# A change to a kernel

A Trainium2 kernel in raw Bass. Each change is traced through the code before it is run; then its result is given, and at the end why.

## The inputs

The reference program's inputs, by name, type and shape:

~~~text
x: float32 [4, 256, 256]
itok_BxS_13_99985: int32 [4, 256]
ctx_2048: float32 [4, 256, 256]
L0_attn_W_in: float32 [1344, 256]
L0_attn_conv_w: float32 [768, 4]
L0_attn_dt_bias: float32 [64]
L0_attn_A_log: float32 [64]
L0_attn_D: float32 [64]
L0_attn_norm_w: float32 [512]
L0_attn_W_out: float32 [256, 512]
L0_ffn_conv_w: float32 [256, 2]
L0_ffn_Wq: float32 [256, 128]
L0_ffn_Wk: float32 [256, 128]
L0_ffn_Wv: float32 [256, 256]
L0_ffn_Wg: float32 [256, 256]
L0_ffn_router_w: float32 [16, 16, 2]
L0_ffn_Wout: float32 [256, 256]
~~~

## The kernel

This version passes the check below. Parts that the changes do not touch are left out, as marked.

~~~python
from contextlib import ExitStack
import concourse.bass as bass
from concourse import mybir
ALU = mybir.AluOpType
ACT = mybir.ActivationFunctionType
F32 = mybir.dt.float32
I32 = mybir.dt.int32
BF16 = mybir.dt.bfloat16
AX_X = mybir.AxisListType.X
P = 128
B, L, D = 4, 256, 256
C = L // P
KD = D // P
HID, H, PH, N = 512, 64, 8, 128
# ... lines 15 to 20 left out
QH, QK, QV = 16, 8, 16
DK, DV = 128, 256
PAIR_AT = [sum(B - d for d in range(lag)) for lag in range(B)]
# ... lines 24 to 33 left out
USES = [NL, NL + 1]
NU = sum(USES)
SUMMED = [n - NL + 1 for n in USES]
NTERM = NU + C
def shape_constants():
# ... lines 39 to 42 left out
    for s, (lv, i) in enumerate(SRC):
# ... lines 44 to 47 left out
    for lv, (par, blk) in enumerate(LEVELS):
# ... lines 49 to 54 left out
    inv_freq = (1.0 / np.float32(10000.0) ** (np.arange(0, QK, 2, dtype=np.float32) / np.float32(QK))).astype(np.float32)
    ang = np.arange(B, dtype=np.float32)[:, None] * inv_freq[None, :]
    cos, sin = np.cos(ang), np.sin(ang)
    rot = np.zeros((P, C, B, 2, QK), np.float32)
    rot[:, :, :, 0] = np.concatenate([cos, cos], 1)
    rot[:, :, :, 1] = np.concatenate([-sin, sin], 1)
    sign = np.ones((P, 1), np.float32)
    sign[P // 2:] = -1.0
    return {"decay_masks": decay.reshape(P, -1), "cb_masks": cb.reshape(P, -1), "ident": ident,
            "rot": rot.reshape(P, -1), "sign": sign}
def decoder_layer(nc, t, out):
    ctx = ExitStack()
    with ctx:
        def sb(name, shape, dt=F32):
            return ctx.enter_context(nc.sbuf_tensor(name, shape, dt))
        def sem(name):
            return ctx.enter_context(nc.semaphore(name))
        PS = ctx.enter_context(nc.psum_tensor("PS", [P, 8, 512], F32))
        x_all = sb("x_all", [P, C * B, D])
        w_out = sb("w_out", [P, MZ, D])
        conv_w = sb("conv_w", [P, MX, 4])
        norm_w = sb("norm_w", [P, MZ])
        d_bc = sb("d_bc", [P, H])
        dt_bias = sb("dt_bias", [P, 1])
        a_log = sb("a_log", [P, 1])
        sign = sb("sign", [P, 1])
        ident = sb("ident_sb", [P, P])
        decay_m = sb("decay_m", [P, NSLOT + 1, P])
        cb_m = sb("cb_m", [P, NL, P])
        ctxw = sb("ctxw", [P, E, KD, D])
# ... lines 85 to 90 stand in the diff
        st = sb("st", [P, B * C, 6])
        mv = sb("mv", [P, B * C, 2])
        ve = sb("ve", [P, B * C])
        rs = sb("rs", [P, B * C])
        mhalf = sb("mhalf", [P, B * C])
        eps_col = sb("eps_col", [P, 1])
        ones = sb("ones", [P, 1])
        avec = sb("avec", [P, 1])
        zT_all = sb("zT_all", [P, MZ, B * L])
        xs_all = sb("xs_all", [P, B * C, HID])
        cb_all = sb("cb_all", [P, B, C + 1, P])
        dtok_all = sb("dtok_all", [P, B * C, P])
        ARENA = 28100
        arena = sb("arena", [P, ARENA])
        def places(region, at, *shapes):
            views = []
            for shape in shapes:
                size = 1
                for n in shape:
                    size *= n
                assert at + size <= region.shape[1]
                v = region[:, at:at + size]
                names = "abcde"[:len(shape)]
                if len(shape) > 1:
                    v = v.rearrange(f"p ({' '.join(names)}) -> p {' '.join(names)}",
                                    **dict(zip(names[1:], shape[1:])))
                views.append(v)
                at += size
            return views
        hT_all, acc, xc, dt_raw, sp1, sp2 = places(
            arena, 0, (KD, B * L), (MX, L), (MX, L), (B * L,), (B * L,), (B * L,))
        ex_all, src = places(arena, 0, (B, NSLOT, C, H), (C, NS, HID))
        CHUNKS = B * NSLOT * C * H + C * NS * HID
        cbm, junk, xsd, srcx, coefd, yzT, sq, cbd, ms, rms, term = places(
            arena, CHUNKS, (C, NL + 1, P), (C, P), (C, HID), (HID,), (C, H), (C, MZ, P), (C, MZ, P),
            (C,), (C,), (C,), (NTERM, HID))
        h_sb, ids_f, ge_f, w_in = places(arena, CHUNKS, (2, C, D), (B * L,), (3, B * L // 2), (KD, WIN))
# ... lines 128 to 142 stand in the diff
        def before(b, per, k):
            return per * b + k
        sems = {}
        def counted(name, per):
            sems[name] = (sem(name), per)
            return sems[name][0]
        in_x = [sem(f"in_x{c}") for c in range(C)]
        in_ident, in_dt, in_w1, in_small, in_const, in_ids, in_late = (sem(n) for n in
            ("in_ident", "in_dt", "in_w1", "in_small", "in_const", "in_ids", "in_late"))
# ... lines 152 to 205 left out
        x2_ready = counted("x2_ready", 1)
        set3 = sem("set3")
        ln3 = counted("ln3", 5)
        rs3_ready = counted("rs3_ready", 1)
        pm_far_ready = counted("pm_far_ready", 1)
        h3_ready = counted("h3_ready", 1)
        h3T_ps = counted("h3T_ps", 1)
        h3T_sb = counted("h3T_sb", 1)
        conv3 = counted("conv3", 2)
# ... lines 215 to 223 stand in the diff
        oc_ready, osq_ready, ocg_ready, hvar_ready, dev_ready, og_ready = (sem(n) for n in
            ("oc_ready", "osq_ready", "ocg_ready", "hvar_ready", "dev_ready", "og_ready"))
        ogT_ps, ogT_sb, o3_ps, out_ready = (sem(n) for n in ("ogT_ps", "ogT_sb", "o3_ps", "out_ready"))
# ... lines 227 to 232 stand in the diff
            body(0, first=True, last=False)
            with eng.Fori(1, B - 1) as b:
                body(b, first=False, last=False)
            body(B - 1, first=False, last=True)
        def tok(ap, b):
            return ap[..., bass.ts(b, L)]
        def heads(ap):
            return ap.rearrange("p (h d) -> p h d", d=PH)
        def over_head(ap):
            return ap.unsqueeze(2).broadcast_to([P, H, PH])
# ... lines 243 to 249 left out
        def terms(c):
            at = sum(USES[:c]) + c
            return [*range(at, at + USES[c] + 1)]
        block = ctx.enter_context(nc.Block())
        @block.sync
        def _(sp):
# ... lines 256 to 269 left out
            sp.dma_start(decay_m[:, :, :], t["decay_masks"].rearrange("p (s j) -> p s j", j=P)).then_inc(in_const, 16)
            sp.dma_start(cb_m[:, :, :], t["cb_masks"].rearrange("p (s j) -> p s j", j=P)).then_inc(in_const, 16)
# ... lines 272 to 275 left out
            sp.dma_start(w3[:, :, :], t["w3"].rearrange("(k p) n -> p k n", p=P)).then_inc(in_late, 16)
            sp.dma_start(conv3_w[:, :, :], t["conv3_w"].rearrange("(k p) w -> p k w", p=P)).then_inc(in_late, 16)
            sp.dma_start(rw[:, :, :, :], t["router_w"].partition_broadcast(P)).then_inc(in_late, 16)
            sp.dma_start(w_out3[:, :, :], t["w_out3"].rearrange("(k p) n -> p k n", p=P)).then_inc(in_late, 16)
            sp.dma_start(rot[:, :, :, :], t["rot"].rearrange("p (i s d) -> p i s d", i=C * B, s=2)).then_inc(in_late, 16)
            for c in range(C):
                for i in range(2):
                    sp.wait_ge(out_ready, 2 * c + i + 1)
                    slots = slice(c * B + 2 * i, c * B + 2 * i + 2)
# ... lines 285 to 288 left out
        def _(pe):
            for name in ("hT_ps", "xbc_ps", "z_ps", "tok_ps", "ex_ps", "p_ps", "yT_ps", "o1_ps",
                         "h2T_ps", "s_ps", "y2_ps", "h3T_ps", "pr_ps"):
                pe.sem_inc(*sems[name])
            pe.wait_ge(in_ident, 16)
            with pe.Fori(0, B // 2) as pair:
                for i in range(2):
                    pe.wait_ge(hT_sb, before(pair, 2, i + 1))
# ... lines 297 to 310 left out
            def xbc_product(b):
                for q in range(MX // 2):
                    pe.wait_ge(taps, before(b, 18, 6 * q + 6))
# ... lines 314 to 319 left out
            def z_product(b):
                pe.wait_ge(z_sb, before(b, 1, 1))
# ... lines 322 to 326 left out
            def by_token(b):
                pe.wait_ge(tok_sb, before(b, 3, 3))
# ... lines 329 to 353 left out
            def exponents(b):
                pe.wait_ge(ex_sb, before(b, 2, 2))
# ... lines 356 to 365 left out
            def product(b, c, u, lv):
                if u < 2:
                    pe.wait_ge(p_taken, before(b, NU, NU - 1 + u))
# ... lines 369 to 386 left out
            def sum_terms(b, c):
                pe.wait_ge(p_taken, after(b, NU, sum(USES[:c + 1])))
                pe.wait_ge(summed, after(b, sum(SUMMED), sum(SUMMED[:c + 1])))
                pe.wait_ge(yz_ready, after(b, C, c) if c else before(b, C, C))
# ... lines 391 to 399 left out
            def project(b, c):
                pe.wait_ge(yz_ready, after(b, C, c + 1))
                pe.wait_ge(x1_ready, after(b, C, c) if c else before(b, C, C))
# ... lines 403 to 409 left out
            def expert_transpose(j):
                pe.wait_ge(hm_ready, before(j, 1, 1))
# ... lines 412 to 417 left out
            def chunks(b, first, last):
                for c in range(C):
# ... lines 420 to 422 left out
                    for j, lv in enumerate(levels_of(c)):
                        product(b, c, sum(USES[:c]) + j, lv)
                        if not (first and c == 0) and j == 1:
                            sum_terms(*gate)
                        if c == 0 and j == 1 and not last:
                            exponents(b + 1)
                        if not (first and c == 0):
# ... lines 430 to 433 left out
                        if last and c and j == 1:
                            pe.wait_ge(ex_sb, after(B - 1, 2, 2))
                            expert_transpose(0)
            pe.wait_ge(in_const, 32)
# ... lines 438 to 446 left out
            def up(b, m):
                pe.wait_ge(hm_ready, after(b, 1, 1))
                pe.wait_ge(p_ready, before(b, 1, 1))
# ... lines 450 to 455 left out
            def down(b):
                pe.wait_ge(pm_ready, after(b, 1, 1))
                pe.wait_ge(pm_far_ready, after(b, 1, 1))
                pe.wait_ge(x2_ready, before(b, 1, 1))
# ... lines 460 to 465 left out
            def retention_transpose(b):
                pe.wait_ge(h3T_sb, before(b, 1, 1))
                pe.wait_ge(h3_ready, after(b, 1, 1))
                for c in range(2):
                    for k in range(KD):
                        mm = pe.transpose(PS[:, 3, (c * KD + k) * P:(c * KD + k + 1) * P],
                                          h3[:, c, k * P:(k + 1) * P], ident[:, :])
                mm.then_inc(h3T_ps, 1)
# ... lines 474 to 482 stand in the diff
                for c in range(2):
                    for k in range(KD):
                        mm = pe.matmul(PS[:, 6, c * DV:(c + 1) * DV], xc3[:, c, k, :],
                                       w3[:, k, 2 * DK + DV:], start=(k == 0), stop=(k == KD - 1))
                mm.then_inc(pr_ps, 1)
            def experts(b, first, last):
                up(b, 0)
                if first:
# ... lines 491 to 494 left out
                if not first:
                    queries_values(b - 1)
                    if not last:
                        output_gates(b - 1)
                if not last:
                    expert_transpose(b + 1)
                if first:
# ... lines 502 to 504 left out
                if last:
                    output_gates(b - 1)
            passes(pe, experts)
            retention_transpose(B - 1)
# ... lines 509 to 514 stand in the diff
                    if c:
                        pe.wait_ge(ogT_sb, i + 1)
                    for b in range(2):
                        for k in range(KD):
                            col = (b * KD + k) * P
                            mm = pe.transpose(PS[:, i, col:col + P],
                                              og[:, c, 2 * i * DV + col:2 * i * DV + col + P], ident[:, :])
                    mm.then_inc(ogT_ps, 1)
                if c:
                    pe.wait_ge(pr_sb, after(B - 1, 3, 3))
# ... lines 525 to 532 left out
        def _(act):
            for name in ("hT_sb", "tap3", "z_sb", "xc_ready", "tok_sb", "ex_sb", "sq_ready", "diag_sum", "seam_ready",
                         "sg_ready", "h3T_sb", "xc3_ready", "pr_sb"):
# ... lines 536 to 538 left out
            with act.Fori(0, B // 2) as pair:
                for i in range(2):
                    act.wait_ge(hT_ps, after(pair, 2, i + 1))
                    act.wait_ge(in_ident, 16)
                    act.activation(hT_all[:, :, bass.ds((2 * pair + i) * L, L)],
# ... lines 544 to 556 left out
            def copy_by_token(b):
                for c in range(C):
                    act.wait_ge(tok_ps, after(b, 3, c + 1))
                    act.wait_ge(in_w1, 32)
                    act.activation(xs_all[:, b * C + c, :], PS[:, 7 - c, :], ACT.Copy).then_inc(tok_sb, 1)
# ... lines 562 to 565 left out
            def in_projection(b, first, last):
                for q in range(MX // 2):
                    act.wait_ge(xbc_ps, after(b, 3, q + 1))
                    act.wait_ge(xc_ready, before(b, 3, q + 1))
                    for m in range(2):
                        ins = act.activation(acc[:, 2 * q + m, :], PS[:, 2 + q, m * L:(m + 1) * L], ACT.Identity,
                                             scale=conv_w[:, 2 * q + m, 3:4])
                    ins.then_inc(tap3, 1)
# ... lines 574 to 579 left out
                act.wait_ge(tok_ps, before(b, 3, 3))
# ... lines 581 to 599 left out
            def squares(b, c):
                act.wait_ge(o1_ps, before(b, C, c + 1))
                act.wait_ge(yz_ready, after(b, C, c + 1))
                act.activation(sq[:, c, :, :], yzT[:, c, :, :], ACT.Square).then_inc(sq_ready, 1)
            def seam_copy(b):
                act.wait_ge(p_taken, before(b, NU, USES[0] + 1))
                act.wait_ge(in_w1, 32)
                act.activation(cbm[:, 1, NL, :], cb_all[:, b, C, :], ACT.Copy).then_inc(seam_ready, 1)
            def diagonal(b, c):
                act.wait_ge(coef_ready, before(b, C, c + 1))
                act.wait_ge(diag_ready, after(b, C, c + 1))
                act.activation(junk[:, c, :], junk[:, c, :], ACT.Copy, accum_out=cbd[:, c:c + 1]).then_inc(diag_sum, 1)
            def chunks(b, first, last):
                seam_copy(b)
                if not first:
                    squares(b - 1, 1)
                if not last:
# ... lines 617 to 619 left out
                if not last:
# ... lines 621 to 627 left out
            def expert_silu(b):
                act.wait_ge(p_ready, before(b, 1, 1))
# ... lines 630 to 632 left out
            def retention_silu(j):
                act.wait_ge(pr_ps, before(j, 2, 2))
                act.wait_ge(conv3, after(j, 2, 2))
                act.activation(xc3[:, :, :, :], cacc[:, :, :, :], ACT.Silu).then_inc(xc3_ready, 1)
                act.wait_ge(in_late, 96)
                act.activation(h3_prev[:, prev_slot(j) + 1, :, :],
                               PS[:, 3, KD * P:].rearrange("p (k t) -> p k t", k=KD), ACT.Copy).then_inc(h3T_sb, 1)
            def retention_parts(j):
                act.wait_ge(rot_ready, before(j, 2, 2))
                act.wait_ge(pr_ps, after(j, 2, 1))
                act.activation(qk[:, :, 0:DK], PS[:, 4:6, 0:DK], ACT.Silu)
                act.activation(qk[:, :, DK:2 * DK], PS[:, 4:6, DK:2 * DK], ACT.Copy).then_inc(pr_sb, 1)
                act.activation(v_all[:, bass.ds(2 * j, 2), :], PS[:, 4:6, 2 * DK:2 * DK + DV], ACT.Copy)\
                   .then_inc(pr_sb, 1)
                act.wait_ge(pr_ps, after(j, 2, 2))
# ... lines 648 to 660 stand in the diff
                    act.activation(ogT[:, c, 2 * i:2 * i + 2, :, :].rearrange("p b k t -> p (b k t)"), PS[:, i, :],
                                   ACT.Copy).then_inc(ogT_sb, 1)
            def head_deviations(c):
                act.wait_ge(hvar_ready, c + 1)
                act.activation(dev[:, c, :], var[:, c, :], ACT.Sqrt, scale=1.0 / QV, bias=eps_col[:, :])\
                   .then_inc(dev_ready, 1)
            def experts(b, first, last):
                if not first:
                    retention_silu(b - 1)
                expert_silu(b)
                if last:
                    scores(0)
                if not first:
# ... lines 674 to 680 left out
            scores(1)
            copy_ogT(0)
            head_squares(1)
            head_deviations(1)
            copy_ogT(1)
# ... lines 686 to 692 stand in the diff
            pool.wait_ge(var_ready, 1)
            pool.wait_ge(pool_setup, 1)
            pool.tensor_tensor(rs[:, :], ve[:, :], mhalf[:, :], ALU.pow).then_inc(rstd_ready, 1)
            pool.wait_ge(in_ids, 32)
            per = VOCAB // E
# ... lines 698 to 700 left out
            pool.tensor_scalar(mask[:, 0, :], ge[:, 0, :], -1.0, 1.0, ALU.mult, ALU.add)
            for i in range(1, E - 1):
                pool.tensor_tensor(mask[:, i, :], ge[:, i - 1, :], ge[:, i, :], ALU.subtract)
            pool.tensor_copy(mask[:, E - 1, :], ge[:, E - 2, :]).then_inc(masks_ready, 1)
            pool.wait_ge(masks_ready, 1)
            pool.wait_ge(in_const, 32)
            pool.wait_ge(tok_sb, after(0, 3, 3))
            def masked_products(b, c):
                pool.wait_ge(p_taken, before(b, NU, sum(USES[:c + 1])))
                pool.wait_ge(diag_sum, before(b, C, c + 1))
                pool.wait_ge(in_const, 32)
                pool.tensor_tensor(cbm[:, c, 0:NL:NL - 1, :], cb_m[:, 0:NL:NL - 1, :],
                                   cb_all[:, b, c, :].unsqueeze(1).broadcast_to([P, 2, P]), ALU.mult)
                for lv in range(1, NL - 1):
                    four = dict(i=4, r=LEVELS[lv][1])
                    ins = pool.tensor_tensor(cbm[:, c, lv, :].rearrange("p (i q r) -> p i q r", **four),
                                             cb_m[:, lv, :].rearrange("p (i q r) -> p i q r", **four),
                                             by_block(cb_all[:, b, c, :], lv), ALU.mult)
                ins.then_inc(cbm_ready, 1)
                pool.tensor_tensor(junk[:, c, :], cb_all[:, b, c, :], ident[:, :], ALU.mult).then_inc(diag_ready, 1)
            def first_sources(b, c):
                pool.wait_ge(ex_sb, after(b, 2, 1))
                pool.wait_ge(xsd_ready, after(b, C, c + 1))
                pool.wait_ge(in_const, 32)
                for s in range(BY_POOL):
                    ins = pool.tensor_tensor(heads(src[:, c, s, :]), heads(xsd[:, c, :]),
                                             over_head(ex_all[:, b, s, c, :]), ALU.mult)
                    if s in (2, BY_POOL - 1):
                        ins.then_inc(src0_ready, 1)
            def add_term(b, c, j):
                own, n = terms(c)[0], sum(SUMMED[:c]) + j
# ... lines 732 to 736 left out
                pool.tensor_tensor(term[:, own, :], term[:, own, :], term[:, terms(c)[1 + j], :], ALU.add)\
# ... lines 738 to 744 left out
            def chunks(b, first, last):
                for c in range(C):
                    behind = (b, 0) if c else (b - 1, 1)
                    ahead = (b + 1, 0) if c else (b, 1)
                    if not (last and c):
                        masked_products(*ahead)
                    add_term(b, c, 0)
                    if not (last and c):
                        first_sources(*ahead)
                    if last and c == 0:
# ... lines 755 to 757 left out
                    if not (first and c == 0):
# ... lines 759 to 765 left out
            def retention_rstd(j):
                pool.wait_ge(ln3, after(j, 5, 5))
                pool.tensor_tensor(rs3[:, :], ve3[:, :], mhalf[:, 0:2], ALU.pow).then_inc(rs3_ready, 1)
            def mask_products(j):
                pool.wait_ge(y2_ps, before(j, 1, 1))
                pool.wait_ge(p_ready, after(j, 1, 1))
                pool.wait_ge(in_const, 32)
                for e in range(E // 2, E):
# ... lines 774 to 803 stand in the diff
                    pool.tensor_tensor(pv[:, c, at * DV:(at + n) * DV].rearrange("p (h d) -> p h d", d=QV),
                                       v_all[:, c * B:c * B + n, :].rearrange("p b (h d) -> p (b h) d", d=QV),
                                       wl[:, c, at * QH:(at + n) * QH].unsqueeze(2).broadcast_to([P, n * QH, QV]),
                                       ALU.mult).then_inc(pv_pool, 1)
                pool.wait_ge(pv_pool, 2 * (c + 1))
                far, near = PAIR_AT[B - 1] * DV, (PAIR_AT[B - 2] + 1) * DV
                pool.tensor_tensor(pv[:, c, near:near + DV], pv[:, c, near:near + DV], pv[:, c, far:far + DV], ALU.add)\
# ... lines 811 to 820 stand in the diff
                if not first:
                    retention_rstd(b - 1)
                if last:
                    own_position(0)
                mask_products(b)
                if first:
# ... lines 827 to 839 stand in the diff
        @block.vector
# ... lines 841 to 847 stand in the diff
                dve.wait_ge(in_x[i // B], 16)
                dve.bn_stats(st[:, i, :], x_all[:, i, :]).then_inc(v_setup, 1)
            for i in range(B * C):
                dve.wait_ge(v_setup, i + 1)
                ins = dve.bn_aggr(mv[:, i, :], st[:, i, :])
            ins.then_inc(v_setup, 1)
            dve.wait_ge(v_setup, B * C + 1)
            dve.tensor_scalar(ve[:, :], mv[:, :, 1], EPS, None, ALU.add).then_inc(var_ready, 1)
            dve.wait_ge(rstd_ready, 1)
            with dve.Fori(0, B // 2) as pair:
                for i in range(2):
                    dve.wait_ge(hT_ps, before(pair, 2, i + 1))
                    for c in range(C):
                        x = 2 * pair + (i + c * B)
                        ins = dve.tensor_scalar(h_sb[:, i, c, :], x_all[:, x, :], mv[:, x, 0:1], rs[:, bass.ds(x, 1)],
                                                ALU.subtract, ALU.mult)
                    ins.then_inc(h_ready, 1)
            dve.wait_ge(in_dt, 64)
            for i in range(2):
                dve.wait_ge(dt_ps, i + 1)
                dve.wait_ge(sp_act, i + 1)
                dve.tensor_scalar(dt_raw[:, i * 2 * L:(i + 1) * 2 * L], PS[:, i, :], dt_bias[:, :], 0.0,
                                  ALU.add, ALU.max).then_inc(sp_dve, 1)
# ... lines 871 to 873 left out
            dve.tensor_tensor(dt_raw[:, :], dt_raw[:, :], sp1[:, :], ALU.add).then_inc(sp_dve, 1)
# ... lines 875 to 877 left out
            with dve.Fori(0, B) as b:
                for q in range(MX // 2):
                    dve.wait_ge(tap3, after(b, 3, q + 1))
                    for tap in range(1, 4):
                        for m in range(2):
# ... lines 883 to 885 left out
                            dve.scalar_tensor_tensor(acc[:, 2 * q + m, tap:], PS[:, 2 + q, m * L:(m + 1) * L - tap],
                                                     conv_w[:, 2 * q + m, 3 - tap:4 - tap], acc[:, 2 * q + m, tap:],
                                                     ALU.mult, ALU.add).then_inc(taps, 1)
            dve.wait_ge(in_small, 48)
            for m in range(MZ):
                ins = dve.tensor_scalar(w_out[:, m, :], w_out[:, m, :], norm_w[:, m:m + 1], None, ALU.mult)
            ins.then_inc(w_out_ready, 1)
            dve.wait_ge(masks_ready, 1)
            dve.wait_ge(dtok_sb, 1)
            def dt_xs(b, c):
                i = b * C + c
                dve.wait_ge(src0_ready, before(b, 4, 2 * c + 2))
                dve.tensor_tensor(heads(xsd[:, c, :]), heads(xs_all[:, i, :]), over_head(dtok_all[:, i, 0:H]),
                                  ALU.mult).then_inc(xsd_ready, 1)
            def decayed(b, c, slots):
                dve.wait_ge(xsd_ready, after(b, C, c + 1))
                dve.wait_ge(ex_sb, after(b, 2, 2 if slots[-1] >= EARLY else 1))
                for s in slots:
                    ins = dve.tensor_tensor(heads(src[:, c, s, :]), heads(xsd[:, c, :]),
                                            over_head(ex_all[:, b, s, c, :]), ALU.mult)
                    if s == NS - 1:
                        ins.then_inc(src1_ready, 1)
# ... lines 908 to 912 left out
            def own_factor(b, c):
                dve.wait_ge(diag_sum, after(b, C, c + 1))
                dve.scalar_tensor_tensor(coefd[:, c, :], dtok_all[:, b * C + c, 0:H], cbd[:, c:c + 1], d_bc[:, :],
                                         ALU.mult, ALU.add).then_inc(coef_ready, 1)
            def own_term(b, c):
                dve.wait_ge(yT_ps, before(b, C, c + 1))
# ... lines 919 to 928 left out
            def gate(b, c):
                dve.wait_ge(o1_ps, before(b, C, c + 1))
                dve.wait_ge(yT_ps, after(b, C, c + 1))
                dve.tensor_tensor(yzT[:, c, :, :], PS[:, 6, :].rearrange("p (m t) -> p m t", m=MZ),
                                  zT_all[:, :, bass.ds((b * C + c) * P, P)], ALU.mult).then_inc(yz_ready, 1)
# ... lines 934 to 937 left out
            def residual(b, c):
                i = b + c * B
                dve.wait_ge(rms_ready, after(b, C, c + 1))
                dve.scalar_tensor_tensor(x_all[:, i, :], PS[:, 7, 0:D], rms[:, c:c + 1], x_all[:, i, :],
                                         ALU.mult, ALU.add).then_inc(x1_ready, 1)
            def statistics(b, chain, stats, moments, v_eps):
# ... lines 944 to 950 left out
                dve.tensor_tensor(v_eps[:, :], moments[:, :, 1], v_eps[:, :], ALU.add).then_inc(chain, 1)
            def normalise(b, rstd_done, moments, rstd, done, dst):
                dve.wait_ge(rstd_done, after(b, 1, 1))
                for c in range(C):
                    ins = dve.tensor_scalar(dst[:, c, :], x_all[:, b * C + c, :], moments[:, c, 0:1], rstd[:, c:c + 1],
                                            ALU.subtract, ALU.mult)
                ins.then_inc(done, 1)
            def mask_tokens(b):
                dve.wait_ge(h2T_ps, after(b, 1, 1))
                for e in range(E):
                    ins = dve.tensor_tensor(hm[:, e, :, :], PS[:, 0, :].rearrange("p (k t) -> p k t", k=KD),
                                            mask[:, e, bass.ts(b, L)].unsqueeze(1).broadcast_to([P, KD, L]), ALU.mult)
                ins.then_inc(hm_ready, 1)
            def chunks(b, first, last):
                for c in range(C):
# ... lines 966 to 968 left out
                    for j, lv in enumerate(steps):
# ... lines 970 to 975 left out
                        if not (last and c):
# ... lines 977 to 987 left out
                        if not (first and c == 0) and j == 3:
                            residual(*behind)
                        if last:
# ... lines 991 to 1002 left out
            def gate_up(b):
                dve.wait_ge(pm_far_ready, before(b, 1, 1))
# ... lines 1005 to 1007 left out
                dve.wait_ge(y2_ps, before(b, 1, 1))
                dve.wait_ge(p_ready, after(b, 1, 1))
                for e in range(E // 2):
                    ins = dve.tensor_tensor(pm[:, e, :, :], p[:, :, :],
                                            mask[:, e, bass.ts(b, L)].unsqueeze(1).broadcast_to([P, KD, L]), ALU.mult)
                ins.then_inc(pm_ready, 1)
            def expert_residual(b):
                dve.wait_ge(y2_ps, after(b, 1, 1))
                dve.tensor_tensor(x_all[:, bass.ts(b, C), :], PS[:, 2, :].rearrange("p (c n) -> p c n", c=C),
                                  x_all[:, bass.ts(b, C), :], ALU.add).then_inc(x2_ready, 1)
            def convolve(j):
                now = PS[:, 3, :].rearrange("p (i k t) -> p i k t", i=2, k=KD)
                dve.wait_ge(h3T_sb, before(j, 1, 1))
                dve.wait_ge(h3T_ps, after(j, 1, 1))
                for k in range(KD):
                    ins = dve.tensor_scalar(cacc[:, :, k, :], now[:, :, k, :], conv3_w[:, k, 1:2], None, ALU.mult)
                ins.then_inc(conv3, 1)
                dve.wait_ge(conv3, after(j, 2, 1))
                for i in range(2):
                    for k in range(KD):
                        prev = now[:, 0, k, :] if i else h3_prev[:, prev_slot(j), k, :]
                        ins = dve.scalar_tensor_tensor(cacc[:, i, k, :], prev, conv3_w[:, k, 0:1], cacc[:, i, k, :],
# ... lines 1030 to 1041 stand in the diff
                ins.then_inc(chain3, 1)
                dve.wait_ge(chain3, n_links[0])
            def by_head(ap, width):
                return ap.rearrange("p (h d) -> p h d", d=width)
            def by_slot(ap, width):
# ... lines 1047 to 1055 stand in the diff
                    at, n = PAIR_AT[lag], B - lag
                    dve.tensor_tensor(eq[:, c, at * QH:(at + n) * QH], ind[:, c, lag * QH:], ind[:, c, 0:n * QH],
                                      ALU.is_equal)
                link(dve.memset(cnt[:, c, :], 1.0))
                for lag in range(1, B):
                    at, n = PAIR_AT[lag], B - lag
                    link(dve.tensor_tensor(cnt[:, c, lag * QH:], cnt[:, c, lag * QH:], eq[:, c, at * QH:(at + n) * QH],
                                           ALU.add))
                link(dve.reciprocal(sc[:, c, :], cnt[:, c, :]))
                scale = float(QK) ** -0.5
                dve.wait_ge(th_ready, c + 1)
# ... lines 1067 to 1072 stand in the diff
                    ins = dve.tensor_tensor(prod[:, c, at * DK:(at + n) * DK].rearrange("p (b n) -> p b n", b=n),
                                            q_all[:, s0 + lag:s0 + B, :], k_all[:, s0:s0 + n, :], ALU.mult)
                link(ins)
                own = B * QH
                dve.tensor_reduce(wl[:, c, own:], by_head(prod[:, c, B * DK:], QK), AX_X, ALU.add)
                dve.wait_ge(prod0_ready, c + 1)
                link(dve.tensor_reduce(wl[:, c, 0:own], by_head(prod[:, c, 0:B * DK], QK), AX_X, ALU.add))
                link(dve.tensor_tensor(wl[:, c, own:], wl[:, c, own:], eq[:, c, own:], ALU.mult))
                for lag in reversed(range(B)):
                    at, n = PAIR_AT[lag], B - lag
                    ins = dve.tensor_tensor(wl[:, c, at * QH:(at + n) * QH], wl[:, c, at * QH:(at + n) * QH],
                                            sc[:, c, lag * QH:], ALU.mult)
                ins.then_inc(wl_ready, 1)
# ... lines 1086 to 1107 stand in the diff
                    dve.wait_ge(osq_ready, 2 * c + i + 1)
                    ins = dve.tensor_reduce(v[:, 2 * i * QH:(2 * i + 2) * QH], by_head(osq[:, c, two_positions(i)], QV), AX_X,
                                            ALU.add)
# ... lines 1111 to 1117 stand in the diff
                        .then_inc(og_ready, 1)
            def retention_residual(c):
                for i in range(2):
                    dve.wait_ge(o3_ps, 2 * c + i + 1)
                    rows = x_all[:, c * B + 2 * i:c * B + 2 * i + 2, :]
                    dve.tensor_tensor(rows, PS[:, OUT_BANKS[c][i], :].rearrange("p (b n) -> p b n", n=D), rows,
                                      ALU.add).then_inc(out_ready, 1)
            def experts(b, first, last):
                if first:
                    dve.wait_ge(x1_ready, after(B - 1, C, 1))
                if not last:
                    statistics(b + 1, ln2, st2, mv2, ve2)
                    normalise(b + 1, rs2_ready, mv2, rs2, h2_ready, h2)
                if not first:
                    expert_residual(b - 1)
                    dve.wait_ge(x2_ready, after(b - 1, 1, 1))
                    dve.memset(ve3[:, :], 0.0)
                    statistics(b - 1, ln3, st3, mv3, ve3)
                    normalise(b - 1, rs3_ready, mv3, rs3, h3_ready, h3)
                if not first:
                    convolve(b - 1)
                gate_up(b)
# ... lines 1140 to 1145 stand in the diff
                if first:
# ... lines 1147 to 1160 stand in the diff
            expert_residual(B - 1)
            dve.wait_ge(x2_ready, after(B - 1, 1, 1))
            statistics(B - 1, ln3, st3, mv3, ve3)
# ... lines 1164 to 1183 stand in the diff
    "norm_w": (HID,), "w_out": (HID, D), "ids": (B, L), "ctxT": (E, D, D), "w3": (D, 2 * DK + 2 * DV),
    "conv3_w": (D, 2), "router_w": (QH, QV, 2), "w_out3": (D, D),
}
def kernel(x, itok_BxS_13_99985, ctx_2048, L0_attn_W_in, L0_attn_conv_w, L0_attn_dt_bias, L0_attn_A_log, L0_attn_D,
           L0_attn_norm_w, L0_attn_W_out, L0_ffn_conv_w, L0_ffn_Wq, L0_ffn_Wk, L0_ffn_Wv, L0_ffn_Wg,
# ... lines 1189 to 1195 left out
    arrays = {
# ... lines 1197 to 1201 left out
        "w3": np.concatenate([np.asarray(w) for w in (L0_ffn_Wq, L0_ffn_Wk, L0_ffn_Wv, L0_ffn_Wg)], 1),
# ... lines 1203 to 1205 left out
    assert all(arrays[k].shape == s for k, s in _INS.items())
# ... lines 1207 to 1214 left out
~~~

## The check

Each version is built for the chip and then run in the instruction-level simulator with its race detector on. The run must end, and the outputs must be finite and agree with the reference within bounds. A version can fail by a data race, a semaphore race, a deadlock, NaN or inf, wrong values, a read of memory that it has not written, or a refusal by the build. The simulator fills memory that was never written with NaN and refuses most reads of bytes that still belong to an earlier tile.

## Change 1, to the kernel above

~~~diff
--- before.py
+++ after.py
@@ -85,6 +85,7 @@
         w3 = sb("w3", [P, KD, 2 * DK + 2 * DV])
         conv3_w = sb("conv3_w", [P, KD, 2])
         rw = sb("rw", [P, QH, QV, 2])
+        w_route = sb("w_route", [P, KD, QH])
         w_out3 = sb("w_out3", [P, KD, D])
         rot = sb("rot_sb", [P, C * B, 2, QK])
         mask = sb("mask", [P, E, B * L], BF16)
@@ -128,15 +129,15 @@
         ids = ids_f.bitcast(I32)
         ge = ge_f.bitcast(BF16)
         (h2, hm, st2, mv2, ve2, rs2, st3, mv3, ve3, rs3, q_all, k_all, v_all, g_all, delta, rwd, h3, sg, p,
-         h3_prev, cacc, xc3, qk, ra, rb, vr, prod, pv, wl, eq, ind, th, cnt, sc, mu, var, rsh, dev, osq) = places(
+         h3_prev, cacc, xc3, qk, ra, rb, wv_part, wv_mean, prod, pv, wl, eq, ind, th, cnt, sc, var, rsh, dev, osq) = places(
             arena, 0, (2, D), (E, KD, L), (2, 6), (2, 2), (2,), (2,), (2, 6), (2, 2), (2,), (2,),
             (C * B, DK), (C * B, DK), (C * B, DV), (C * B, DV), (C * B, QH), (DV,), (2, D), (KD, L), (KD, L),
-            (C * 3, KD, P), (2, KD, P), (2, KD, P), (2, 2 * DK), (2, 2 * DK), (2, 2 * DK), (2, DV),
+            (C * 3, KD, P), (2, KD, P), (2, KD, P), (2, 2 * DK), (2, 2 * DK), (2, 2 * DK), (KD, DV), (KD, QH),
             (C, NPAIR * DK), (C, NPAIR * DV), (C, NPAIR * QH), (C, NPAIR * QH), (C, B * QH), (C, B * QH),
-            (C, B * QH), (C, B * QH), (C, B * QH), (C, B * QH), (C, B * QH), (C, B * QH), (C, B * DV))
+            (C, B * QH), (C, B * QH), (C, B * QH), (C, B * QH), (C, B * QH), (C, B * DV))
         assert 2 * D + E * KD * L + 64 <= 2 * NSLOT * C * H
         pm, ogT = places(zT_all.rearrange("p m t -> p (m t)"), 0, (E, KD, L), (C, B, KD, P))
-        oc, og = places(xs_all.rearrange("p i n -> p (i n)"), 0, (C, B * DV), (C, B * DV))
+        og, = places(xs_all.rearrange("p i n -> p (i n)"), 0, (C, B * DV))
         OUT_BANKS = ((2, 7), (3, 4))
         def after(b, per, k):
             return per * (b + 1) + k
@@ -215,9 +216,10 @@
         xc3_ready = counted("xc3_ready", 1)
         pr_ps = counted("pr_ps", 2)
         pr_sb = counted("pr_sb", 3)
-        rot_parts = counted("rot_parts", 3)
+        rot_same = counted("rot_same", 1)
+        rot_cross = counted("rot_cross", 1)
         rot_ready = counted("rot_ready", 2)
-        dl_ready = counted("dl_ready", 2)
+        dl_ready = counted("dl_ready", 1)
         th_ready, prod0_ready, wl_ready, pv_pool, pv_far = (sem(n) for n in
             ("th_ready", "prod0_ready", "wl_ready", "pv_pool", "pv_far"))
         chain3 = sem("chain3")
@@ -227,6 +229,10 @@
         stored = sem("stored")
         def prev_slot(j):
             return j + (j // 2 if isinstance(j, int) else 0)
+        def by_rotated(ap):
+            return ap.rearrange("p i (h d) -> p i h d", d=QK)
+        def rotation(j, part, a, z):
+            return rot[:, bass.ds(2 * j, 2), part, a:z].unsqueeze(2).broadcast_to([P, 2, 2 * QH, z - a])
         def two_positions(i):
             return slice(2 * i * DV, (2 * i + 2) * DV)
         def passes(eng, body):
@@ -474,9 +480,15 @@
             def queries_values(b):
                 pe.wait_ge(xc3_ready, after(b, 1, 1))
                 pe.wait_ge(pr_sb, before(b, 3, 3))
+                pe.wait_ge(dl_ready, before(b, 1, 1))
+                pe.wait_ge(set3, 6)
                 for c in range(2):
                     for k in range(KD):
-                        mm = pe.matmul(PS[:, 4 + c, :], xc3[:, c, k, :], w3[:, k, 0:2 * DK + DV],
+                        pe.matmul(PS[:, 4 + c, :], xc3[:, c, k, :], w3[:, k, 0:2 * DK + DV],
+                                  start=(k == 0), stop=(k == KD - 1))
+                for c in range(2):
+                    for k in range(KD):
+                        mm = pe.matmul(PS[:, 7, c * QH:(c + 1) * QH], xc3[:, c, k, :], w_route[:, k, :],
                                        start=(k == 0), stop=(k == KD - 1))
                 mm.then_inc(pr_ps, 1)
             def output_gates(b):
@@ -509,6 +521,7 @@
             queries_values(B - 1)
             output_gates(B - 1)
             pe.wait_ge(x2_ready, after(B - 1, 1, 1))
+            pe.wait_ge(dl_ready, after(B - 1, 1, 1))
             for c in range(C):
                 for i in range(2):
                     pe.wait_ge(og_ready, 2 * c + i + 1)
@@ -648,13 +661,14 @@
                 act.activation(g_all[:, bass.ds(2 * j, 2), :], PS[:, 6, :].rearrange("p (i n) -> p i n", i=2), ACT.Silu)\
                    .then_inc(pr_sb, 1)
             def scores(c):
-                act.wait_ge(dl_ready, after(2 * c + 1, 2, 2))
+                act.wait_ge(dl_ready, after(2 * c + 1, 1, 1))
                 act.activation(th[:, c, :], delta[:, c * B:(c + 1) * B, :].rearrange("p b h -> p (b h)"), ACT.Tanh,
                                scale=0.5).then_inc(th_ready, 1)
             def head_squares(c):
                 for i in range(2):
                     act.wait_ge(oc_ready, 2 * c + i + 1)
-                    act.activation(osq[:, c, two_positions(i)], oc[:, c, two_positions(i)], ACT.Square).then_inc(osq_ready, 1)
+                    act.activation(osq[:, c, two_positions(i)], pv[:, c, two_positions(i)], ACT.Square)\
+                       .then_inc(osq_ready, 1)
             def copy_ogT(c):
                 for i in range(2):
                     act.wait_ge(ogT_ps, 2 * c + i + 1)
@@ -686,7 +700,7 @@
         @block.gpsimd
         def _(pool):
             for name in ("cbm_ready", "src0_ready", "summed", "diag_ready", "rms_ready", "rs2_ready", "rs3_ready", "pm_far_ready",
-                         "rot_parts", "rot_ready"):
+                         "rot_cross"):
                 pool.sem_inc(*sems[name])
             pool.memset(mhalf[:, :], -0.5).then_inc(pool_setup, 1)
             pool.memset(eps_col[:, :], EPS).then_inc(eps_set, 1)
@@ -774,30 +788,20 @@
                     ins = pool.tensor_tensor(pm[:, e, :, :], p[:, :, :],
                                              mask[:, e, bass.ts(j, L)].unsqueeze(1).broadcast_to([P, KD, L]), ALU.mult)
                 ins.then_inc(pm_far_ready, 1)
-            def rotate(j):
-                half = QK // 2
-                qkh, rah, rbh = (z.rearrange("p i (h d) -> p i h d", d=QK) for z in (qk, ra, rb))
-                def table(part, a, z):
-                    return rot[:, bass.ds(2 * j, 2), part, a:z].unsqueeze(2).broadcast_to([P, 2, 2 * QH, z - a])
+            def rotate_across(j):
                 pool.wait_ge(pr_sb, after(j, 3, 1))
                 pool.wait_ge(in_const, 32)
-                pool.tensor_tensor(rah, qkh, table(0, 0, QK), ALU.mult).then_inc(rot_parts, 1)
-                pool.tensor_tensor(rbh[:, :, :, 0:half], qkh[:, :, :, half:QK], table(1, 0, half),
-                                   ALU.mult).then_inc(rot_parts, 1)
-                pool.tensor_tensor(rbh[:, :, :, half:QK], qkh[:, :, :, 0:half], table(1, half, QK),
-                                   ALU.mult).then_inc(rot_parts, 1)
-                pool.wait_ge(rot_parts, after(j, 3, 3))
-                pool.wait_ge(in_const, 32)
-                pool.tensor_tensor(q_all[:, bass.ds(2 * j, 2), :], ra[:, :, 0:DK], rb[:, :, 0:DK], ALU.add)\
-                    .then_inc(rot_ready, 1)
-                pool.tensor_tensor(k_all[:, bass.ds(2 * j, 2), :], ra[:, :, DK:2 * DK], rb[:, :, DK:2 * DK], ALU.add)\
-                    .then_inc(rot_ready, 1)
+                for a, z, other in ((0, QK // 2, QK // 2), (QK // 2, QK, 0)):
+                    ins = pool.tensor_tensor(by_rotated(rb)[:, :, :, a:z],
+                                             by_rotated(qk)[:, :, :, other:other + QK // 2], rotation(j, 1, a, z), ALU.mult)
+                ins.then_inc(rot_cross, 1)
             def own_position(c):
                 pool.wait_ge(rot_ready, after(2 * c + 1, 2, 2))
                 pool.tensor_tensor(prod[:, c, 0:B * DK].rearrange("p (b n) -> p b n", b=B),
                                    q_all[:, c * B:(c + 1) * B, :], k_all[:, c * B:(c + 1) * B, :], ALU.mult)\
                     .then_inc(prod0_ready, 1)
             def far_values(c):
+                pool.wait_ge(pr_sb, after(2 * c + 1, 3, 2))
                 pool.wait_ge(wl_ready, c + 1)
                 for lag in (B - 1, B - 2):
                     at, n = PAIR_AT[lag], B - lag
@@ -811,10 +815,11 @@
                     .then_inc(pv_far, 1)
             def gated(c):
                 pool.wait_ge(pr_sb, after(2 * c + 1, 3, 3))
-                pool.wait_ge(oc_ready, 2 * c + 2)
-                pool.tensor_tensor(og[:, c, :], oc[:, c, :],
-                                   g_all[:, c * B:(c + 1) * B, :].rearrange("p b n -> p (b n)"), ALU.mult)\
-                    .then_inc(ocg_ready, 1)
+                for i in range(2):
+                    pool.wait_ge(oc_ready, 2 * c + i + 1)
+                    pool.tensor_tensor(og[:, c, two_positions(i)], pv[:, c, two_positions(i)],
+                                       g_all[:, c * B + 2 * i:c * B + 2 * i + 2, :].rearrange("p b n -> p (b n)"),
+                                       ALU.mult).then_inc(ocg_ready, 1)
             def experts(b, first, last):
                 if not last:
                     expert_rstd(b + 1)
@@ -827,13 +832,13 @@
                     inverse_rms(B - 1, 1)
                 if last:
                     far_values(0)
+                if not first:
+                    rotate_across(b - 1)
                 if last:
                     retention_rstd(B - 1)
-                if not first:
-                    rotate(b - 1)
             passes(pool, experts)
             gated(0)
-            rotate(B - 1)
+            rotate_across(B - 1)
             own_position(1)
             far_values(1)
             gated(1)
@@ -841,7 +846,7 @@
         def _(dve):
             for name in ("h_ready", "taps", "xsd_ready", "src1_ready", "srcx_ready", "coef_ready", "own_ready", "p_taken",
                          "yz_ready", "ms_ready", "x1_ready", "ln2", "h2_ready", "hm_ready", "p_ready", "pm_ready",
-                         "x2_ready", "ln3", "h3_ready", "conv3", "dl_ready"):
+                         "x2_ready", "ln3", "h3_ready", "conv3", "dl_ready", "rot_same", "rot_ready"):
                 dve.sem_inc(*sems[name])
             dve.memset(ones[:, :], 1.0)
             for i in range(B * C):
@@ -1030,12 +1035,35 @@
                                                        ALU.mult, ALU.add)
                 ins.then_inc(conv3, 1)
             def route(j):
-                dve.wait_ge(pr_sb, after(j, 3, 2))
-                dve.tensor_tensor(vr[:, :, :], v_all[:, bass.ds(2 * j, 2), :], rwd.unsqueeze(1).broadcast_to([P, 2, DV]),
-                                  ALU.mult).then_inc(dl_ready, 1)
-                dve.wait_ge(dl_ready, after(j, 2, 1))
-                dve.tensor_reduce(delta[:, bass.ds(2 * j, 2), :], vr.rearrange("p i (h d) -> p i h d", d=QV), AX_X,
-                                  ALU.add).then_inc(dl_ready, 1)
+                dve.wait_ge(pr_ps, after(j, 2, 1))
+                dve.tensor_copy(delta[:, bass.ds(2 * j, 2), :], PS[:, 7, 0:2 * QH].rearrange("p (i h) -> p i h", i=2))\
+                   .then_inc(dl_ready, 1)
+            def rotate_same(j):
+                dve.wait_ge(pr_sb, after(j, 3, 1))
+                dve.tensor_tensor(by_rotated(ra), by_rotated(qk), rotation(j, 0, 0, QK), ALU.mult).then_inc(rot_same, 1)
+            def rotated(j):
+                dve.wait_ge(rot_same, after(j, 1, 1))
+                dve.wait_ge(rot_cross, after(j, 1, 1))
+                for part, dst in enumerate((q_all, k_all)):
+                    own = slice(part * DK, (part + 1) * DK)
+                    dve.tensor_tensor(dst[:, bass.ds(2 * j, 2), :], ra[:, :, own], rb[:, :, own], ALU.add)\
+                       .then_inc(rot_ready, 1)
+            def router_and_values():
+                wv = w3[:, :, 2 * DK:2 * DK + DV]
+                dve.tensor_tensor(rwd.rearrange("p (h d) -> p h d", h=QH), rw[:, :, :, 1], rw[:, :, :, 0],
+                                  ALU.subtract).then_inc(set3, 1)
+                dve.wait_ge(set3, 1)
+                dve.tensor_tensor(wv_part, wv, rwd.unsqueeze(1).broadcast_to([P, KD, DV]), ALU.mult).then_inc(set3, 1)
+                for k in range(KD):
+                    ins = dve.tensor_reduce(wv_mean[:, k, :], by_head(wv[:, k, :], QV), AX_X, ALU.add)
+                ins.then_inc(set3, 1)
+                dve.wait_ge(set3, 3)
+                for k in range(KD):
+                    ins = dve.tensor_reduce(w_route[:, k, :], by_head(wv_part[:, k, :], QV), AX_X, ALU.add)
+                ins.then_inc(set3, 1)
+                for k in range(KD):
+                    dve.scalar_tensor_tensor(by_head(wv[:, k, :], QV), over(wv_mean[:, k, :], QH, QV), -1.0 / QV,
+                                             by_head(wv[:, k, :], QV), ALU.mult, ALU.add).then_inc(set3, 1)
             n_links = [0]
             def link(ins):
                 n_links[0] += 1
@@ -1047,9 +1075,8 @@
                 return ap.rearrange("p b (h d) -> p (b h) d", d=width)
             def over(ap, n, width):
                 return ap.unsqueeze(2).broadcast_to([P, n, width])
-            def pair_weights(c):
+            def choices(c):
                 s0 = c * B
-                dve.wait_ge(dl_ready, after(2 * c + 1, 2, 2))
                 link(dve.tensor_scalar(ind[:, c, :], delta[:, s0:s0 + B, :].rearrange("p b h -> p (b h)"), 0.0, None,
                                        ALU.is_gt))
                 for lag in range(1, B):
@@ -1067,6 +1094,8 @@
                 link(dve.scalar_tensor_tensor(th[:, c, :], th[:, c, :], -1.0, th[:, c, :], ALU.mult, ALU.max))
                 link(dve.tensor_scalar(th[:, c, :], th[:, c, :], 0.5 * scale, 0.5 * scale, ALU.mult, ALU.add))
                 link(dve.tensor_tensor(sc[:, c, :], sc[:, c, :], th[:, c, :], ALU.mult))
+            def pair_weights(c):
+                s0 = c * B
                 dve.wait_ge(rot_ready, after(2 * c + 1, 2, 2))
                 for lag in range(1, B):
                     at, n = PAIR_AT[lag], B - lag
@@ -1086,22 +1115,18 @@
                 dve.wait_ge(wl_ready, c + 1)
             def weigh(c, lag):
                 s0, at, n = c * B, PAIR_AT[lag], B - lag
+                dve.wait_ge(pr_sb, after(2 * c + 1, 3, 2))
                 link(dve.tensor_tensor(by_head(pv[:, c, at * DV:(at + n) * DV], QV),
                                        by_slot(v_all[:, s0:s0 + n, :], QV),
                                        over(wl[:, c, at * QH:(at + n) * QH], n * QH, QV), ALU.mult))
             def sum_values(c, lag):
+                assert B == 4
                 at, n = PAIR_AT[lag], B - lag
                 if lag == B - 2:
                     dve.wait_ge(pv_far, c + 1)
-                link(dve.tensor_tensor(pv[:, c, lag * DV:B * DV], pv[:, c, lag * DV:B * DV],
-                                       pv[:, c, at * DV:(at + n) * DV], ALU.add))
-            def centre(c):
-                o = by_head(pv[:, c, 0:B * DV], QV)
-                link(dve.tensor_reduce(mu[:, c, :], o, AX_X, ALU.add))
-                for i in range(2):
-                    hs = slice(2 * i * QH, (2 * i + 2) * QH)
-                    dve.scalar_tensor_tensor(by_head(oc[:, c, two_positions(i)], QV), over(mu[:, c, hs], 2 * QH, QV), -1.0 / QV,
-                                             o[:, hs, :], ALU.mult, ALU.add).then_inc(oc_ready, 1)
+                dve.tensor_tensor(pv[:, c, lag * DV:B * DV], pv[:, c, lag * DV:B * DV],
+                                  pv[:, c, at * DV:(at + n) * DV], ALU.add).then_inc(oc_ready, 1)
+                dve.wait_ge(oc_ready, 2 * c + lag)
             def scale_heads(c):
                 v, r = var[:, c, :], rsh[:, c, :]
                 for i in range(2):
@@ -1111,7 +1136,7 @@
                 ins.then_inc(hvar_ready, 1)
                 dve.wait_ge(dev_ready, c + 1)
                 link(dve.reciprocal(r, dev[:, c, :]))
-                dve.wait_ge(ocg_ready, c + 1)
+                dve.wait_ge(ocg_ready, 2 * c + 2)
                 for i in range(2):
                     part = by_head(og[:, c, two_positions(i)], QV)
                     dve.tensor_tensor(part, part, over(r[:, 2 * i * QH:(2 * i + 2) * QH], 2 * QH, QV), ALU.mult)\
@@ -1140,6 +1165,7 @@
                 if first:
                     mean_square(B - 1, 1)
                 if last:
+                    choices(0)
                     pair_weights(0)
                 if not last:
                     mask_tokens(b + 1)
@@ -1147,14 +1173,14 @@
                     residual(B - 1, 1)
                     for c in range(C):
                         dve.memset(h3_prev[:, 3 * c, :, :], 0.0)
-                    dve.tensor_tensor(rwd.rearrange("p (h d) -> p h d", h=QH), rw[:, :, :, 1], rw[:, :, :, 0],
-                                      ALU.subtract).then_inc(set3, 1)
-                    dve.wait_ge(set3, 1)
+                    router_and_values()
                     dve.wait_ge(x1_ready, after(B - 1, C, C))
-                elif last:
-                    weigh(0, 0)
                 else:
+                    if last:
+                        weigh(0, 0)
                     route(b - 1)
+                    rotate_same(b - 1)
+                    rotated(b - 1)
             gate(B - 1, 1)
             dve.wait_ge(in_late, 96)
             passes(dve, experts)
@@ -1164,20 +1190,20 @@
             normalise(B - 1, rs3_ready, mv3, rs3, h3_ready, h3)
             weigh(0, 1)
             convolve(B - 1)
-            route(B - 2)
             sum_values(0, 1)
             sum_values(0, 2)
-            centre(0)
             scale_heads(0)
             route(B - 1)
+            rotate_same(B - 1)
+            choices(1)
+            rotated(B - 1)
             pair_weights(1)
             weigh(1, 0)
             weigh(1, 1)
             sum_values(1, 1)
             sum_values(1, 2)
-            centre(1)
+            scale_heads(1)
             retention_residual(0)
-            scale_heads(1)
             retention_residual(1)
 _INS = {
     "x": (B, L, D), "w_in": (D, WIN), "conv_w": (MX * P, 4), "dt_bias": (P, 1), "a_log": (P, 1), "d": (H,),
~~~

### Trace

1. The diff, hunk by hunk.
   - New SBUF tensor `w_route` [P, KD, QH], 128 bytes per partition.
   - Arena: `vr` becomes `wv_part`, `wv_mean` is added, and `mu` goes. `oc` leaves `xs_all`, so `og` starts at 0.
   - Semaphores: `rot_parts` becomes `rot_same` and `rot_cross`; `dl_ready` goes from 2 per pass to 1.
   - PE: `queries_values` gains two waits and a product into bank 7. The tail gains a `dl_ready` wait.
   - ACT: `scores` uses the new count, and `head_squares` reads `pv`.
   - Pool: `rotate_across` replaces `rotate`; `far_values` and `gated` get new waits; two calls swap.
   - DVE: new `route`, `rotate_same`, `rotated`, `router_and_values` and `choices`. `centre` is removed, `sum_values` increments `oc_ready`, and the call order changes.

2. Arena. `vr` (2, DV) and `wv_part` (KD, DV) are both 512 elements. `wv_mean` adds 32 and `mu` removed 2·64 = 128, so the end moves down by 96. `wv_part` is now written in the first pass. Could chunk data still be live there? `router_and_values()` follows `gate(B - 1, 1)`, whose `yT_ps` wait puts every product and term sum behind it. It also follows `residual(B - 1, 1)`, which waits on `rms_ready`. The NL and NS values are left out, but the readers of `src`, `cbm` and `term` are finished by then.

3. Weights. `rwd` takes set3 to 1, `wv_part` to 2, `wv_mean` to 3, and `w_route` to 4. The two in-place centrings make 5 and 6. `dve.wait_ge(set3, 3)` stands before the reads of `wv_part` and `wv_mean`, and before `wv` is overwritten. PE waits `set3, 6`. DVE waited `in_late, 96` before the passes, so `w3` and `rw` have landed. `wv_part` is taken from the uncentred weights, so delta is the old sum. Value weights centred per head make each head's weighted sum zero-mean, because the pair weight is constant over a head. Dropping `centre` keeps the arithmetic.

4. Bank 7. Two groups go to columns 0:16 and 16:32. The first is complete before the second starts, so clearing the bank's written-bits does no harm. Previous reader: `residual(B - 1, 1)` reads `PS[:, 7, 0:D]`, and it precedes set3 = 6. Reuse: `before(b, 1, 1)` is 1 for b=0 (the initial increment), 2 for b=1 and 4 for b=3. `route` provides 2, 3, 4 and 5. The tail writes bank 7 through `OUT_BANKS[0]` only after `dl_ready` reaches 5. Could `up` use bank 7? Its lines are left out, but in the first pass DVE's `gate_up` precedes the residual that still needs bank 7, so an `up` of the next pass there, which waits only for `hm_ready` and that `gate_up`'s `p_ready`, could have destroyed it.

5. Rotation. ACT rewrites `qk` after `rot_ready, before(j, 2, 2)`, which is 2, 4, 6, 8. `rotated(j-1)` gives that value only after both `rot_same` and `rot_cross`, so both readers of `qk` are done. Pool writes `rb` after `pr_sb, after(j, 3, 1)`, which carries the same ordering. Pool's read of `rot` is covered through ACT's `in_late, 96` and `pr_sb`. DVE initialises `rot_ready` to 2; after four passes it is 10, which equals `after(3, 2, 2)`.

6. Deadlock in the last body? DVE runs `pair_weights(0)`, `weigh(0, 0)`, `route(2)`, `rotate_same(2)`, `rotated(2)`. Pool runs `own_position(0)`, `mask_products(3)`, `far_values(0)`, `rotate_across(2)`, then `retention_rstd(3)`. `far_values(0)` needs `wl_ready` 1, already issued by then, and `rot_cross` comes before the `ln3` wait. PE's `queries_values(3)` needs `dl_ready` 4, which `route(2)` gives. No cycle. In the tail, `scale_heads(1)` before `retention_residual(0)` needs ACT's `copy_ogT(0)`, which needs only PE's c=0 transposes; the c=1 output uses banks 3 and 4. No cycle there either.

7. Values. For c=0, lag 1 adds to `pv` slots 1..3 and gives oc_ready 1; slots 0 and 1 are then final. Lag 2 adds to slots 2 and 3 and gives 2. ACT and Pool take `two_positions(0)` at 1 and `two_positions(1)` at 2. DVE's in-place lag 2 touches only slots 2 and 3, disjoint from the early read. `ocg_ready` reaches 2c+2 from two increments per c. All match.

8. Same-engine reads after the removed wait. The old `pair_weights(c)` began with `dve.wait_ge(dl_ready, after(2 * c + 1, 2, 2))`. The new `choices(c)` begins directly with `link(dve.tensor_scalar(ind[:, c, :], delta[:, s0:s0 + B, :]...` and `link` waits only after its instruction. Who orders the `delta` writes by `route`?
   - c=0: `route(0)` and `route(1)` ran in earlier bodies. `rotated(1)` then waited on `rot_same`, incremented by a DVE instruction behind `route(1)` on the in-order engine. Closed.
   - c=1: the tail is `route(B - 1)`, `rotate_same(B - 1)`, `choices(1)`. `route(3)` writes `delta[:, 6:8, :]` and increments `dl_ready` to 5. `rotate_same(3)` waits `pr_sb, after(3, 3, 1)` = 13, ACT's write of `qk`, which depends on `pr_ps` and the older `rot_ready`, not on `dl_ready` 5. The `rot_same` wait sits in `rotated(B - 1)`, behind `choices(1)`.

9. Does anything else close c=1? `choices(1)` reads `delta[:, 4:8, :]`. The `th_ready` wait would carry `dl_ready` 5 through `scores(1)`, but it comes after `ind`, `eq`, `cnt` and the reciprocal. So nothing orders `route(3)`'s write before the `ind` read except queue position. The Trainium skill's Vector engine page ("The DRAIN you can't avoid") says queue position does not make a same-engine read-after-write safe. It also says one intervening DVE operation removed the stale read on silicon, and `rotate_same(3)` is one, so the value may well be right. A detector that works from semaphores has no edge to credit. The surrounding code places a wait at such dependences: `dve.wait_ge(x2_ready, ...)` after the residual, every `link`, and `dve.wait_ge(set3, 1)`.

10. Other new same-engine pairs. `rotated` waits `rot_same` before reading `ra`; `sum_values(c, 2)` follows the `oc_ready` wait of lag 1; `scale_heads` waits `osq_ready`. Only `delta` in `choices(1)` is bare.

11. Weighing. The space, bank 7, count, cycle and arithmetic questions closed. The single fault is the DVE write of `delta` by `route(3)` against the DVE read in `choices(1)`, present on every schedule because the missing edge is in the program. The forecast is a data race on `delta`; the remaining doubt is whether the detector credits the intervening instruction.

Verdict before the run: it fails with a data race (chance of passing: 20 in 100).

### Result

The version failed with a data race.

~~~text
RaceCondition: Single-core race (core 0)
READ(arena) without proper synchronization with prior op WRITE(arena) which is DVE instruction #412, but this READ is only synchronized with DVE instructions through #409.
Prior Instruction I-2972 : DVE TensorCopy wait:S[pr_ps]>=9 out=[dt.float32@arena_set+8840:[[28100, 128], [1, 32]]] in=[dt.float32@PS_set+3584:[[4096, 128], [1, 32]]]  update:S[dl_ready]++1
Current Instruction I-2975 : DVE TensorScalarPtr out=[dt.float32@arena_set+23688:[[28100, 128], [1, 64]]] in=[dt.float32@arena_set+8808:[[28100, 128], [1, 64]], 0] op0=AluOpType.is_gt reverse0=False op1=AluOpType.bypass reverse1=False apply_transpose=False is_tensor_scalar_addr=False is_scalar_tensor_tensor=False is_tensor_tensor_scan=False negate_second_output=False  update:S[chain3]++1
~~~

## Trying a fix

Steps 8 and 9 found this fault: I-2972 is `route(3)` writing 32 `delta` elements at 8840, I-2975 the `ind` read in `choices(1)` of 64 from 8808. DVE's write is #412; the read is synchronized only through #409. `choices` needs the removed `dl_ready` wait at the new count.

~~~diff
--- before.py
+++ after.py
@@ -1078,4 +1078,5 @@
             def choices(c):
                 s0 = c * B
+                dve.wait_ge(dl_ready, after(2 * c + 1, 1, 1))
                 link(dve.tensor_scalar(ind[:, c, :], delta[:, s0:s0 + B, :].rearrange("p b h -> p (b h)"), 0.0, None,
                                        ALU.is_gt))
~~~

The wait asks for 3 at c=0 and 5 at c=1. The initial increment plus `route(0)` and `route(1)` give 3, and `route(3)` gives 5, all issued earlier on DVE, so no cycle arises. No space changes. The remaining risk is a later fault in the c=1 tail, which the first message could have hidden; its `pv` and `oc_ready` steps repeat those of c=0. Chance of passing: 86 in 100.

The patched version passed the check.

The passing run confirms that the restored edge settles the reported race and that no later fault in the tail trips the check; it shows nothing of a chip, where the patched version was not run. The patch cures the fault. At c=0 the wait adds no order, since step 8 shows that case closed already. A wait for 5 just before `choices(1)` in the tail would also do. No part of the change is given up.

## Why change 1 failed

The deciding rule, from the message, is that queue order alone does not order a DVE read after a DVE write. The original kernel protected the read with the `dl_ready` wait that opened `pair_weights(c)`, 10 for c=1. The Trainium skill's Vector engine page agrees, but its measurement says one intervening DVE operation removes the stale read, and `rotate_same(B - 1)` stands between. Harm on a chip is therefore unlikely by that measurement.

The trace in hindsight. The forecast was right. Step 8 decided it, by separating c=0 from c=1, where the `rot_same` wait comes too late; step 9 showed that the `th_ready` wait is also too late. Both hold. The result settles the doubt left in step 11: the checker does not credit the intervening `rotate_same`. The patched version's pass supports the closures of the other steps in the simulator. Step 4's remark on `up` and bank 7, and step 2's on the last chunk readers, rested partly on left-out lines.

To carry over. When a block is split and moved ahead of other work on the same Vector engine, check that the wait on its input moved with it or that another earlier wait covers that input, and test the last unrolled call, where its producer runs just before, apart from the earlier ones.
